# A change to a kernel

A Trainium2 kernel in raw Bass. Each change is traced through the code before it is run; then its result is given, and at the end why.

## The inputs

From the reference program:

~~~python
kernel_name = 'mk_conv_seq_d2_conv_nchw128_9ff37a'
~~~

The reference program's inputs, by name, type and shape:

~~~text
x: float32 [16, 128, 56, 56]
L0_conv_pos_w: float32 [128, 1, 3, 3]
L0_conv_pos_b: float32 [128]
L0_conv_ln1_g: float32 [128]
L0_conv_ln1_b: float32 [128]
L0_conv_qkv_w: float32 [128, 384]
L0_conv_qkv_b: float32 [384]
L0_conv_lepe_w: float32 [128, 1, 5, 5]
L0_conv_lepe_b: float32 [128]
L0_conv_wo_w: float32 [128, 128]
L0_conv_wo_b: float32 [128]
L0_conv_ln2_g: float32 [128]
L0_conv_ln2_b: float32 [128]
L0_conv_mlp_w1: float32 [128, 384]
L0_conv_mlp_b1: float32 [384]
L0_conv_mlp_w2: float32 [384, 128]
L0_conv_mlp_b2: float32 [128]
L1_conv_conv_w: float32 [128, 128, 3, 3]
L1_conv_conv_b: float32 [128]
L1_conv_gn_w: float32 [128]
L1_conv_gn_b: float32 [128]
L1_conv_in_proj_w: float32 [64, 16]
L1_conv_conv1d_w: float32 [32, 1, 4]
L1_conv_conv1d_b: float32 [32]
L1_conv_x_proj_w: float32 [33, 32]
L1_conv_dt_proj_w: float32 [32, 1]
L1_conv_dt_proj_b: float32 [32]
L1_conv_A_log: float32 [32, 16]
L1_conv_D: float32 [32]
L1_conv_out_proj_w: float32 [16, 32]
~~~

## The kernel

This version passes the check below. Parts that the changes do not touch are left out, as marked.

~~~python
from contextlib import ExitStack
import concourse.bass as bass
from concourse import mybir
FP32 = mybir.dt.float32
BF16 = mybir.dt.bfloat16
U32 = mybir.dt.uint32
ALU = mybir.AluOpType
ACT = mybir.ActivationFunctionType
AXX = mybir.AxisListType.X
IMGS, C, H, W = 16, 128, 56, 56
PIX = H * W
NWIN, WS = 7, 8
WPIX = WS * WS
P2 = NWIN * NWIN
STRIP = WS * W
# ... lines 16 to 19 left out
T, K, DI, NS, G = 8, 16, 32, 16, 4
# ... lines 21 to 23 left out
ONE = 1
TOK = T * C
HALF = NS // 2
NB = IMGS // G
EPS_LN, EPS_GN = 1e-6, 1e-5
_V = {}
def _columns():
    at = 0
# ... lines 32 to 38 left out
def layer0(nc, d, x3_dram, ys_dram):
    ctx = ExitStack()
    with ctx:
        def sb(name, shape, dt=FP32):
            return ctx.enter_context(nc.sbuf_tensor(name, shape, dt))
        sems = []
        def sem(name):
            sems.append(ctx.enter_context(nc.semaphore(name)))
            return sems[-1]
        bank = [ctx.enter_context(nc.psum_tensor(f"bank{i}", [C, 512], FP32)) for i in range(8)]
        vec = sb("vec", [C, NV])
        ident = sb("ident", [C, C])
# ... lines 51 to 89 left out
        VSLOTS = 4
# ... lines 91 to 95 left out
        s_gate = sem("s_gate")
# ... lines 97 to 127 left out
        s_o = sem("s_o")
# ... lines 129 to 152 left out
        LQ = 3
        LROWS = H // (LQ + 1)
        LEPES = LEPE_TAPS * LQ
        LEAD, BODY = 5, 8
# ... lines 157 to 257 left out
        def _(act):
# ... lines 259 to 277 left out
            def window(b, w, par, i=None):
# ... lines 279 to 286 left out
                if i is None or i < NW:
# ... lines 288 to 291 left out
                    for hp in range(2):
                        nc.scalar.activation(prob[:, u, hp], bank[u][:, 256 * hp:256 * hp + 256], ACT.Exp,
                                             bias=nmax[:, u, hp:hp + 1], accum_out=psums[:, u, hp:hp + 1]
                                             ).then_inc(s_p, 1)
            with act.Fori(0, NB) as bq:
                with act.Fori(0, G) as bg:
# ... lines 298 to 310 left out
                    for j in range(2):
                        nc.scalar.activation(qw[:, j], bank[0][:, j * 64:j * 64 + P2], ACT.Identity,
                                             bias=fb[:, j:j + 1], scale=1.0 / WPIX).then_inc(s_qwe, 1)
                    for w in range(LEAD):
                        window(b, w, w % 2, w)
                    def tap_multiply(dy, dx):
# ... lines 317 to 319 left out
                        nc.scalar.activation(product(dx), vpad[:, bass.ds(dy + LQ * LROWS, LROWS), dx:dx + W], ACT.Copy,
                                             scale=vec[:, bass.ds(dy * 5 + dx + _V["lepe_w"][0], 1)]).then_inc(s_lm, 1)
# ... lines 322 to 337 left out
                    for s in range(SN):
                        for j in range(MLP):
# ... lines 340 to 342 left out
                            nc.scalar.activation(hid[:, s % 2, j], bank[3 + j][:, 0:STRIP], ACT.Gelu,
                                                 bias=fb[:, 3 + j:4 + j]).then_inc(s_g, 1)
# ... lines 345 to 349 left out
                    for s in range(SN):
                        act.wait_ge(s_cv, ONE + b * SN + s + 1)
                        p = bank[s % 2]
                        at = s * STRIP
                        lo, up = slice(0, 64), slice(64, 128)
                        n = STRIP if s < SN - 1 else STRIP - WPIX
                        nc.scalar.activation(ysb[lo, at:at + n], p[lo, 0:n], ACT.Identity, bias=v("conv_b", rows=lo))
                        if n < STRIP:
                            nc.scalar.activation(ysb[up, 0:WPIX], p[lo, n:STRIP], ACT.Identity,
                                                 bias=v("conv_b", rows=lo))
                        nc.scalar.activation(ysb[up, WPIX + at:WPIX + at + STRIP], p[up, 0:STRIP], ACT.Identity,
                                             bias=v("conv_b", rows=up)).then_inc(s_ys, 1)
# ... lines 362 to 366 left out
        def _(dve):
# ... lines 368 to 377 left out
            def lepe(b, dy, dx, part):
                src = vpad[:, bass.ds(dy + part * LROWS, LROWS), dx:dx + W]
                dst = oacc[:, part * LROWS:(part + 1) * LROWS, :]
# ... lines 381 to 419 left out
            with dve.Fori(0, NB) as bq:
                with dve.Fori(0, G) as bg:
# ... lines 422 to 500 left out
                    for s in range(SN):
# ... lines 502 to 504 left out
                        nc.vector.scalar_tensor_tensor(out=xs, in0=bank[6 + s % 2][:, 0:STRIP], scalar=v("mb2"),
                                                       in1=xs, op0=ALU.add, op1=ALU.add).then_inc(s_x3, 1)
        @block.tensor
        def _(pe):
# ... lines 509 to 518 left out
            with pe.Fori(0, NB) as bq:
                with pe.Fori(0, G) as bg:
# ... lines 521 to 572 left out
                    def window(w, par, slot, at, i=None):
# ... lines 574 to 591 left out
                        if i is None or 2 <= i <= NW + 1:
                            u = par
                            pe.wait_ge(s_pte, ONE + n - 1)
                            pe.wait_ge(s_vs[slot], ONE + 16 * TOPK * (b * len(range(slot, NW, VSLOTS)) + at))
# ... lines 596 to 602 left out
                            m.then_inc(s_o, 1)
                        if i is None or 1 <= i <= NW:
# ... lines 605 to 608 left out
                            for hp in range(2):
                                for c in range(2):
                                    m = nc.tensor.transpose(bank[2 + u][:, C * (2 * hp + c):C * (2 * hp + c + 1)],
                                                            prob[:, u, hp, C * c:C * (c + 1)], ident[:, :])
# ... lines 613 to 615 left out
                    pe.sem_inc(s_gate, 1)
# ... lines 617 to 624 left out
                    def project(s):
                        if s >= 2:
                            pe.wait_ge(s_x2, ONE + b * SN + s - 1)
                        nc.tensor.matmul(bank[6 + s % 2][:, 0:STRIP], wo[:, :], strip_of(oacc, s),
                                         start=True, stop=False)
                        nc.tensor.matmul(bank[6 + s % 2][:, 0:STRIP], wo[:, :],
                                         att[:, NWIN * s:NWIN * (s + 1), :].rearrange("c w (y x) -> c y w x", y=WS),
                                         start=False, stop=True).then_inc(s_wo, 1)
# ... lines 633 to 635 left out
                    project(0)
                    project(1)
                    cen(0, 1)
                    for s in range(SN):
                        if s + 2 < SN:
                            project(s + 2)
# ... lines 642 to 663 left out
                    for s in range(SN):
# ... lines 665 to 667 left out
                        for k, (dy, dx) in enumerate(PTAPS):
# ... lines 669 to 672 left out
def sequences(nc, d, ys_dram, xr_dram):
    ctx = ExitStack()
    with ctx:
        def sb(name, shape, dt=FP32):
            return ctx.enter_context(nc.sbuf_tensor("b_" + name, shape, dt))
        sems = []
        def sem(name):
            sems.append(ctx.enter_context(nc.semaphore("b_" + name)))
            return sems[-1]
        acc = ctx.enter_context(nc.psum_tensor("b_acc", [C, TOK], FP32))
# ... lines 683 to 688 stand in the diff
        diag_d = sb("diag_d", [C, C])
        negA = sb("negA", [C, NS])
        wx = sb("wx", [C, C])
        wz = sb("wz", [C, C])
        wtap = sb("wtap", [C, 5, C])
        wze = sb("wze", [C, 2, C])
        wdt = sb("wdt", [C, C])
        dtw = sb("dtw", [C, C])
# ... lines 697 to 704 stand in the diff
        pre = sb("pre", [C, TOK])
# ... lines 706 to 712 stand in the diff
        bcs = sb("bcs", [3 * G * HALF, 2, 4, TOK], BF16)
# ... lines 714 to 729 stand in the diff
        s_xe = sem("xe")
        s_z = sem("z")
        s_ze = sem("ze")
        s_d = sem("d")
        s_pre = sem("pre")
        s_el = sem("el")
# ... lines 736 to 746 stand in the diff
        s_st = sem("st")
        s_yd = sem("yd")
        s_y = sem("y")
        s_ym = sem("ym")
        s_o = sem("o")
        s_oe = sem("oe")
        s_os = sem("os")
        def v(name, i=0, n=1):
            at = _V[name][0] + i
            return vec[:, at:at + n]
# ... lines 757 to 777 stand in the diff
                for i in range(2):
# ... lines 779 to 788 stand in the diff
                             (wbc, "xp_bc"), (wout, "w_out"), (pickf, "pick")):
                sp.dma_start(dst[:, :], d[src]).then_inc(s_w, 16)
            sp.dma_start(wtap[:, :, :], d["taps"]).then_inc(s_w, 16)
# ... lines 792 to 798 stand in the diff
                                     ).then_inc(s_bcs, 16)
            def store(n):
# ... lines 801 to 816 stand in the diff
            chunks(sp, body)
            store(NCH - 1)
            sp.wait_ge(s_os, ONE + 16 * NCH)
        @block.gpsimd
# ... lines 821 to 862 stand in the diff
            act.preload_act_table_set("natural_log_exp_and_others")
# ... lines 864 to 923 stand in the diff
                        act.wait_ge(s_st, ONE + 2 * STEPS * n - 2 * STEPS + STEPS * (h + 1))
                for i in states:
                    nc.scalar.activation(dA[:, h, i, :], dt[:, C:TOK], ACT.Exp,
                                         scale=negA[:, HALF * h + i:HALF * h + i + 1]).then_inc(s_a, 1)
            def evac(n):
                act.wait_ge(s_o, ONE + n + 1)
                act.wait_ge(s_os, ONE + 16 * n)
# ... lines 931 to 970 stand in the diff
            dve.wait_ge(s_w, ONE + 16 * N_W)
            nc.vector.memset(wze[:, :, :], 0.0).then_inc(s_p1, 1)
            dve.wait_ge(s_p1, ONE + 1)
            for i in range(5):
                nc.vector.tensor_tensor(out=wtap[:, i], in0=wtap[:, i], in1=wx[:, :], op=ALU.mult)
            nc.vector.tensor_copy(wze[0:64, 0], wz[0:64, :])
            nc.vector.tensor_copy(wze[64:128, 1], wz[64:128, :])
            nc.vector.tensor_scalar(out=diag_d[:, :], in0=ident[:, :], scalar1=v("D"), scalar2=None, op0=ALU.mult)
            nc.vector.tensor_tensor(out=wdt[:, :], in0=wdt[:, :], in1=dtw[:, :], op=ALU.mult).then_inc(s_p1, 1)
            def front(n):
# ... lines 981 to 1007 stand in the diff
                        dve.wait_ge(s_st, ONE + 2 * STEPS * n + STEPS * h + j)
                    now = hh[:, h, :, C * t:C * (t + 1)]
                    if j % 2 == 0:
                        nc.vector.tensor_tensor(out=tmp[:, :, :], in0=dA[:, h, :, C * (t - 1):C * t],
                                                in1=hh[:, h, :, C * (t - 1):C * t], op=ALU.mult).then_inc(s_st, 1)
                    else:
                        nc.vector.tensor_tensor(out=now, in0=tmp[:, :, :], in1=now, op=ALU.add).then_inc(s_st, 1)
                    for f in between.get(j, ()):
# ... lines 1016 to 1038 stand in the diff
            pe.wait_ge(s_w, ONE + 16 * N_W)
# ... lines 1040 to 1052 stand in the diff
                m = 4 - shift
                return nc.tensor.matmul(out[:, C * shift:], w, yT[:, 0:m, :].rearrange("c q m -> c (q m)"),
                                        start=start, stop=stop)
            def conv_even(n, k):
                if k == 0:
                    pe.wait_ge(s_te, ONE + n + 1)
                    pe.wait_ge(s_ze, ONE + 2 * n)
                m = pairs(misc[1], wtap[:, 4 - k], k, k == 0, k == 2)
                if k == 2:
                    m.then_inc(s_x, 1)
            def conv_odd(n, k):
                m = pairs(misc[0], wtap[:, 1 - k], k, k == 0, k == 1)
                if k == 1:
                    m.then_inc(s_x, 1)
            def steps(n, par, h):
                pe.wait_ge(s_xe, ONE + 2 * n + 2)
                nc.tensor.matmul(misc[1 - h][:, :], wdt[:, :],
                                 xc[:, par, 4 * h:4 * h + 4, :].rearrange("c t m -> c (t m)"),
                                 start=True, stop=True).then_inc(s_d, 1)
            def bc(n, par, h):
                pe.wait_ge(s_pre, ONE + 2 * n + h + 1)
# ... lines 1074 to 1093 stand in the diff
                    pe.wait_ge(s_ym, ONE + n)
                m = nc.tensor.matmul(acc[:, HT * j:HT * (j + 1)], diag_d[:, :],
                                     xc[:, par, 4 * j:4 * j + 4, :].rearrange("c t m -> c (t m)"),
                                     start=True, stop=False)
                if j == 1:
# ... lines 1099 to 1123 stand in the diff
            for k in range(2):
                conv_odd(0, k)
            for h in range(2):
                steps(0, 0, h)
# ... lines 1128 to 1191 stand in the diff
        def sb(name, shape, dt=FP32):
            return ctx.enter_context(nc.sbuf_tensor("c_" + name, shape, dt))
        sems = []
        def sem(name):
            sems.append(ctx.enter_context(nc.semaphore("c_" + name)))
            return sems[-1]
        red = [ctx.enter_context(nc.psum_tensor(f"c_red{i}", [C, 2], FP32)) for i in range(2)]
# ... lines 1199 to 1212 left out
        s_gate = sem("gate")
        s_w = sem("w")
        s_x = [sem("x0"), sem("x1")]
        s_st = sem("st")
# ... lines 1217 to 1228 left out
        def images(eng, body):
            with eng.Fori(0, NB) as q:
                for g in range(G):
                    body(q * G + g, q, g, g % 2)
        @block.sync
        def _(sp):
# ... lines 1235 to 1251 left out
        def _(pool):
            for x in sems:
                pool.sem_inc(x, ONE)
            pool.sem_inc(s_res, FREE)
            for x in s_out:
                pool.sem_inc(x, 32)
        @block.tensor
        def _(pe):
            pe.wait_ge(s_w, ONE + 16 * N_W)
            def body(b, q, g, u):
                pe.wait_ge(s_st, ONE + STATS * (b + 1))
# ... lines 1263 to 1265 left out
        def _(act):
# ... lines 1267 to 1272 left out
            def body(b, q, g, u):
                act.preload_act_table_set("natural_log_exp_and_others")
                act.wait_ge(s_m, ONE + 2 * b + 2)
                nc.scalar.activation(rs[:, u], var[:, u], ACT.Ln, bias=eps[:, 0:1], scale=-1.0).then_inc(s_ln, 1)
                act.wait_ge(s_ln, ONE + 2 * b + 1)
                nc.scalar.activation(rs[:, u], rs[:, u], ACT.Exp, scale=-0.5).then_inc(s_ln, 1)
# ... lines 1279 to 1287 left out
        def _(dve):
            dve.wait_ge(s_w, ONE + 16 * N_W)
            nc.vector.memset(eps[:, :], EPS_GN)
            def body(b, q, g, u):
                dve.wait_ge(s_x[u], ONE + 16 * LOADS * (2 * q + g // 2 + 1))
                for j in range(7):
                    nc.vector.bn_stats(out=stats[:, u, j, :], in_=xr[:, u, STRIP * j:STRIP * (j + 1)]
                                       ).then_inc(s_st, 1)
                dve.wait_ge(s_st, ONE + STATS * b + 7)
                dve.sem_inc(s_gate, 1)
                nc.vector.bn_aggr(out=mv[:, u], in_=stats[:, u].rearrange("c j k -> c (j k)")).then_inc(s_st, 1)
                dve.wait_ge(s_st, ONE + STATS * b + 8)
                nc.vector.scalar_tensor_tensor(out=mv[:, u, 1:2], in0=mv[:, u, 0:1], scalar=mv[:, u, 0:1],
                                               in1=mv[:, u, 1:2], op0=ALU.mult, op1=ALU.add).then_inc(s_st, 1)
# ... lines 1302 to 1308 left out
                nc.vector.tensor_tensor(out=sc[:, u], in0=rs[:, u], in1=v("gn_w"), op=ALU.mult).then_inc(s_sc, 1)
# ... lines 1310 to 1327 left out
def kernel(**inputs):
# ... lines 1329 to 1351 left out
    wx, wz = np.zeros((2, G, K, G, DI), f32), np.zeros((2, G, K, G, DI), f32)
# ... lines 1353 to 1357 left out
    pick = np.zeros((3, G, HALF, HALF, G, DI), f32)
    cw = a[L1 + "conv1d_w"][:, 0, :]
    for g in range(G):
# ... lines 1361 to 1369 left out
        for m in range(4):
            at = 1 + NS * (m // 2) + HALF * (m % 2)
# ... lines 1372 to 1397 left out
~~~

## The check

Each version is built for the chip and then run in the instruction-level simulator with its race detector on. The run must end, and the outputs must be finite and agree with the reference within bounds. A version can fail by a data race, a semaphore race, a deadlock, NaN or inf, wrong values, a read of memory that it has not written, or a refusal by the build. The simulator fills memory that was never written with NaN and refuses most reads of bytes that still belong to an earlier tile. The race detector takes semaphore waits and drains, with what follows from them, as order. Queue order serves between TensorE's matmuls and transposes, except in the row-tile case below; on another engine it does not order a compute instruction's write after an earlier compute instruction's read, whatever the distance. It also counts as data races, when nothing orders them, two engines on one PSUM bank and 32-partition quadrant, reads included; two matmuls from different row tiles of one tiling mode into one bank and quadrant; and two Pool instructions in which different Q7 cores both read or both write the same 16 partitions, the cores being counted from each operand's start partition. A wait on an engine's compute instruction covers its earlier compute instructions. Most reads of SBUF or PSUM bytes last written under another tensor's name are refused, padding included.

## Change 1, to the kernel above

~~~diff
--- before.py
+++ after.py
@@ -683,6 +683,7 @@
         rep = [ctx.enter_context(nc.psum_tensor(f"b_rep{i}", [C, TOK], FP32)) for i in range(2)]
         misc = [ctx.enter_context(nc.psum_tensor(f"b_misc{i}", [C, 512], FP32)) for i in range(2)]
         NCH = NB * CHUNKS
+        CREPS = 3
         HT = TOK // 2
         vec = sb("vec", [C, NV])
         ident = sb("ident", [C, C])
@@ -697,8 +698,8 @@
         wbc = sb("wbc", [C, C])
         wout = sb("wout", [C, G * K])
         pick = sb("pick", [3 * G * HALF, HALF, C], BF16)
+        nident = sb("nident", [C, C], BF16)
         yc = sb("yc", [C, G, CPX])
-        yr = sb("yr", [C, T, G, K])
         yT = sb("yT", [C, 4, C])
         xc = sb("xc", [C, 2, T, C])
         zs = sb("zs", [C, 2, T, C])
@@ -706,7 +707,6 @@
         sp_ = sb("sp", [C, TOK])
         dt = pre
         uu = sb("uu", [C, TOK])
-        bcf = sb("bcf", [C, TOK])
         hi = sb("hi", [C, TOK], BF16)
         mid = sb("mid", [C, TOK], BF16)
         lo = sb("lo", [C, TOK], BF16)
@@ -714,16 +714,14 @@
         dA = sb("dA", [C, 2, HALF, TOK - C])
         hh = sb("hh", [C, 2, HALF, TOK])
         tmp = sb("tmp", [C, HALF, C])
-        crep = sb("crep", [C, 2, TOK])
+        crep = sb("crep", [C, CREPS, TOK])
         ym = sb("ym", [C, TOK])
         pickf = ym[0:3 * G * HALF, :]
         xo = sb("xo", [C, G, CPX])
-        s_gate = sem("gate")
         s_w = sem("w")
         s_p1 = sem("p1")
         s_p2 = sem("p2")
         s_yc = sem("yc")
-        s_yr = sem("yr")
         s_t = sem("t")
         s_te = sem("te")
         s_x = sem("x")
@@ -736,11 +734,14 @@
         s_dt = sem("dt")
         s_u = sem("u")
         s_bc = sem("bc")
-        s_bce = sem("bce")
-        s_sp = sem("spl")
+        s_hi = sem("hi")
+        s_nhi = sem("nhi")
+        s_mid = sem("mid")
+        s_nmid = sem("nmid")
+        s_lo = sem("lo")
         s_bcs = sem("bcs")
         s_rep = sem("rep")
-        s_use = [sem("use0"), sem("use1")]
+        s_use = sem("use")
         s_ce = sem("ce")
         s_pm = sem("pm")
         s_a = sem("a")
@@ -757,21 +758,37 @@
         N_W = 10
         STEPS = 2 * (T - 1)
         block = ctx.enter_context(nc.Block())
-        def early(n):
-            return isinstance(n, int) and n < 2
         POOLED = (1, 3, 5, 6, 7)
-        def base_b(n, h):
-            return 0 if h == 0 and isinstance(n, int) and n == 0 else 32 * n - 8 + 16 * h
-        def base_c(n, h):
-            if h == 1 and isinstance(n, int) and n == NCH - 1:
-                return 32 * NCH - 8
-            return 32 * n + 16 * (1 + h)
-        def half_b(n, h):
-            return 0 if h == 0 and isinstance(n, int) and n == 0 else 16 * n - 4 + 8 * h
-        def half_c(n, h):
-            return 16 * NCH - 4 if h == 1 and isinstance(n, int) and n == NCH - 1 else 16 * n + 8 * (1 + h)
-        def products(n, h, q):
-            return len(POOLED) * (2 * n + h) + q
+        DIRECT = (0, 2, 4)
+        SLOTS = (("p", 0), ("p", 1), ("p", 2), ("b", 0), ("b", 1), ("b", 2), ("b", 3), ("b", 4), ("p", 3), ("b", 5),
+                 ("b", 6), ("b", 7), ("p", 4), ("d", 0), ("d", 1), ("d", 2))
+        AHEAD = 3
+        NP, ND = len(POOLED), len(DIRECT)
+        SUMMED = (1, 3, 0, 5, 2, 6, 4, 7)
+        def is_first(n):
+            return isinstance(n, int) and n == 0
+        def is_last(n):
+            return isinstance(n, int) and n == NCH
+        def before_end(n, left):
+            return not isinstance(n, int) or n + left < NCH
+        def held(n, h):
+            if is_first(n) and h == 0:
+                return [s for s, (kind, _) in enumerate(SLOTS) if kind == "b"]
+            if is_last(n):
+                return [s for s, (kind, _) in enumerate(SLOTS) if kind != "b"]
+            return list(range(len(SLOTS)))
+        def made(n, h, s):
+            before = 0 if is_first(n) and h == 0 else 32 * n + 16 * h - 8
+            return ONE + before + held(n, h).index(s) + 1
+        def taken(n, h, s):
+            before = 0 if is_first(n) and h == 0 else (HALF + ND) * (2 * n + h) - ND
+            return ONE + before + len([x for x in held(n, h) if x <= s and SLOTS[x][0] != "p"])
+        def copied(n, h, q):
+            return ONE + NP * (2 * n + h - 1) + q + 1
+        def pooled(n, h, q):
+            return ONE + NP * (2 * n + h - 1) + q + 1
+        def all_b(n, h):
+            return taken(n, h, SLOTS.index(("b", HALF - 1)))
         def chunks(eng, body):
             body(0, 0)
             with eng.Fori(0, (NCH - 4) // 2) as k:
@@ -779,10 +796,6 @@
                     body(k * 2 + i + 1, (i + 1) % 2)
             for n in range(NCH - 3, NCH):
                 body(n, n % 2)
-        def is_first(n):
-            return isinstance(n, int) and n == 0
-        def before_end(n, left):
-            return not isinstance(n, int) or n + left < NCH
         @block.sync
         def _(sp):
             for dst, src in ((vec, "vecs"), (ident, "ident"), (wx, "wx"), (wz, "wz"), (wdt, "xp_dt"), (dtw, "dt_w"),
@@ -792,7 +805,7 @@
             def load(n):
                 sp.dma_start(yc[:, :, :], ys_dram[bass.ds(n, 1)].rearrange("a c g p -> c (a g) p")).then_inc(s_yc, 16)
             def split(n, par):
-                sp.wait_ge(s_sp, ONE + 4 * n + 4)
+                sp.wait_ge(s_lo, ONE + 2 * n + 2)
                 for part, src in enumerate((hi, mid, lo)):
                     for m in range(4):
                         sp.dma_start(bcs[32 * part:32 * part + 32, par, m, :], src[32 * m:32 * m + 32, :]
@@ -801,16 +814,16 @@
                 sp.wait_ge(s_oe, ONE + n + 1)
                 sp.dma_start(xr_dram[bass.ds(n, 1)].rearrange("a c g p -> c (a g) p"), xo[:, :, :]).then_inc(s_os, 16)
             load(0)
-            sp.wait_ge(s_yr, ONE + 1)
+            sp.wait_ge(s_t, ONE + 1)
             load(1)
             split(0, 0)
             def body(n, par):
                 if before_end(n, 2):
-                    sp.wait_ge(s_yr, ONE + n + 2)
+                    sp.wait_ge(s_t, ONE + n + 2)
                     load(n + 2)
                 if before_end(n, 1):
                     if not is_first(n):
-                        sp.wait_ge(s_rep, ONE + base_c(n - 1, 1) + HALF)
+                        sp.wait_ge(s_rep, made(n, 0, SLOTS.index(("d", ND - 1))))
                     split(n + 1, 1 - par)
                 if not is_first(n):
                     store(n - 1)
@@ -821,42 +834,21 @@
         def _(pool):
             for x in sems:
                 pool.sem_inc(x, ONE)
-            def reorder(n):
-                pool.wait_ge(s_yc, ONE + 16 * n + 16)
-                pool.wait_ge(s_t, ONE + n)
-                pool.sem_inc(s_gate, 1)
-                nc.gpsimd.tensor_copy(yr[:, :, :, :], yc[:, :, :].rearrange("c g (t k) -> c t g k", k=K)
-                                      ).then_inc(s_yr, 1)
-            def front(n, par):
-                pool.wait_ge(s_sp, ONE + 4 * n + 1)
-                nc.gpsimd.tensor_tensor(out=bcf[:, :], in0=bcf[:, :], in1=hi[:, :], op=ALU.subtract).then_inc(s_sp, 1)
-                pool.wait_ge(s_sp, ONE + 4 * n + 3)
-                nc.gpsimd.tensor_tensor(out=lo[:, :], in0=bcf[:, :], in1=mid[:, :], op=ALU.subtract).then_inc(s_sp, 1)
-                pool.wait_ge(s_dt, ONE + n + 1)
-                if not is_first(n):
-                    for x in s_use:
-                        pool.wait_ge(x, ONE + half_b(n - 1, 1) + HALF // 2)
-                nc.gpsimd.tensor_tensor(out=uu[:, :], in0=dt[:, :], in1=xc[:, par].rearrange("c t m -> c (t m)"),
-                                        op=ALU.mult).then_inc(s_u, 1)
-            def states_out(n, h):
-                pool.wait_ge(s_st, ONE + 2 * STEPS * n + STEPS * (h + 1))
+            def products(n, h):
+                half = 1 - h
+                done = 2 * n + h
+                pool.wait_ge(s_st, ONE + STEPS * done)
                 for q, i in enumerate(POOLED):
-                    pool.wait_ge(s_ce, ONE + products(n, h, q) + 1)
-                    now = hh[:, h, i, :]
-                    nc.gpsimd.tensor_tensor(out=now, in0=crep[:, (h + q) % 2, :], in1=now, op=ALU.mult).then_inc(s_pm, 1)
-            reorder(0)
-            front(0, 0)
-            reorder(1)
+                    pool.wait_ge(s_ce, copied(n, h, q))
+                    now = hh[:, half, i, :]
+                    nc.gpsimd.tensor_tensor(out=now, in0=crep[:, q % CREPS, :], in1=now, op=ALU.mult
+                                            ).then_inc(s_pm, 1)
             def body(n, par):
                 if not is_first(n):
-                    states_out(n - 1, 1)
-                if before_end(n, 1):
-                    front(n + 1, 1 - par)
-                states_out(n, 0)
-                if before_end(n, 2):
-                    reorder(n + 2)
+                    products(n, 0)
+                products(n, 1)
             chunks(pool, body)
-            states_out(NCH - 1, 1)
+            products(NCH, 0)
         @block.scalar
         def _(act):
             act.wait_ge(s_w, ONE + 16 * N_W)
@@ -864,60 +856,58 @@
             nc.scalar.activation(negA[:, :], v("alog", 0, NS), ACT.Exp).then_inc(s_p2, 1)
             act.wait_ge(s_p2, ONE + 1)
             nc.scalar.activation(negA[:, :], negA[:, :], ACT.Copy, scale=-1.0)
+            nc.scalar.activation(nident[:, :], ident[:, :], ACT.Copy, scale=-1.0)
             nc.scalar.activation(pick[:, :, :].rearrange("k n c -> k (n c)"), pickf[:, :], ACT.Copy).then_inc(s_p2, 1)
             act.wait_ge(s_p2, ONE + 2)
             def turned(n):
                 act.wait_ge(s_t, ONE + n + 1)
                 nc.scalar.activation(yT[:, :, :].rearrange("c q m -> c (q m)"), misc[0][:, :], ACT.Copy).then_inc(s_te, 1)
             def copy_c(n, h, q):
-                i = POOLED[q]
-                act.wait_ge(s_rep, ONE + base_c(n, h) + i + 1)
-                if not (is_first(n) and h == 0 and q < 2):
-                    act.wait_ge(s_pm, ONE + products(n, h, q) - 1)
-                nc.scalar.activation(crep[:, (h + q) % 2, :], rep[i % 2][:, :], ACT.Copy).then_inc(s_ce, 1)
-                act.wait_ge(s_ce, ONE + products(n, h, q) + 1)
-                act.sem_inc(s_use[i % 2], 1)
-            def front(n, par, copy=lambda q: None):
+                slot = SLOTS.index(("p", q))
+                act.wait_ge(s_rep, made(n, h, slot))
+                if q >= CREPS:
+                    act.wait_ge(s_pm, pooled(n, h, q - CREPS))
+                elif not (is_first(n) and h == 1):
+                    act.wait_ge(s_pm, pooled(n, h, q) - NP + (NP - 1 - q) // CREPS * CREPS)
+                nc.scalar.activation(crep[:, q % CREPS, :], rep[slot % 2][:, :], ACT.Copy).then_inc(s_ce, 1)
+            def convolved(n, par):
                 for h in range(2):
                     act.wait_ge(s_x, ONE + 2 * n + h + 1)
-                    if h == 0 and not early(n):
+                    if h == 0 and not (isinstance(n, int) and n < 2):
                         act.wait_ge(s_yd, ONE + n - 1)
                     nc.scalar.activation(xc[:, par, h:T:2, :], misc[1 - h][:, :].rearrange("c (q m) -> c q m", m=C),
                                          ACT.Silu, bias=v("c1b")).then_inc(s_xe, 1)
+            def stepped(n):
                 for h in range(2):
-                    copy(h)
                     act.wait_ge(s_d, ONE + 2 * n + h + 1)
                     if h == 0:
                         act.wait_ge(s_u, ONE + n)
                     nc.scalar.activation(pre[:, HT * h:HT * (h + 1)], misc[1 - h][:, :], ACT.Identity, bias=v("dtb")
                                          ).then_inc(s_pre, 1)
-                for h in range(2):
-                    for q in ((2,), (3, 4))[h]:
-                        copy(q)
-                    act.wait_ge(s_bc, ONE + 2 * n + h + 1)
-                    if h == 0:
-                        act.wait_ge(s_sp, ONE + 4 * n)
-                    nc.scalar.activation(bcf[:, HT * h:HT * (h + 1)], misc[1 - h][:, :], ACT.Copy).then_inc(s_bce, 1)
-                act.wait_ge(s_bce, ONE + 2 * n + 2)
-                act.wait_ge(s_bcs, ONE + 16 * 12 * n)
-                nc.scalar.activation(hi[:, :], bcf[:, :], ACT.Copy).then_inc(s_sp, 1)
-                act.wait_ge(s_pre, ONE + 2 * n + 2)
-                nc.scalar.activation(sp_[:, :], pre[:, :], ACT.Abs).then_inc(s_el, 1)
-                act.preload_act_table_set("natural_log_exp_and_others")
-                act.wait_ge(s_el, ONE + 3 * n + 1)
-                nc.scalar.activation(sp_[:, :], sp_[:, :], ACT.Exp, scale=-1.0).then_inc(s_el, 1)
-                act.wait_ge(s_el, ONE + 3 * n + 2)
-                nc.scalar.activation(sp_[:, :], sp_[:, :], ACT.Ln, bias=1.0).then_inc(s_el, 1)
-                act.wait_ge(s_sp, ONE + 4 * n + 2)
-                nc.scalar.activation(mid[:, :], bcf[:, :], ACT.Copy).then_inc(s_sp, 1)
+            def part(n, h, dst, ready, done):
+                act.wait_ge(ready, ONE + 2 * n + h + 1)
+                if h == 0:
+                    act.wait_ge(s_bcs, ONE + 16 * 12 * n)
+                nc.scalar.activation(dst[:, HT * h:HT * (h + 1)], misc[1 - h][:, :], ACT.Copy).then_inc(done, 1)
+            def softplus(n, k):
+                if k == 0:
+                    act.wait_ge(s_pre, ONE + 2 * n + 2)
+                    act.wait_ge(s_dt, ONE + n)
+                    nc.scalar.activation(sp_[:, :], pre[:, :], ACT.Abs).then_inc(s_el, 1)
+                elif k == 1:
+                    act.wait_ge(s_el, ONE + 3 * n + 1)
+                    nc.scalar.activation(sp_[:, :], sp_[:, :], ACT.Exp, scale=-1.0).then_inc(s_el, 1)
+                else:
+                    act.wait_ge(s_el, ONE + 3 * n + 2)
+                    nc.scalar.activation(sp_[:, :], sp_[:, :], ACT.Ln, bias=1.0).then_inc(s_el, 1)
             def gates(n, par):
                 for h in range(2):
                     act.wait_ge(s_z, ONE + 2 * n + h + 1)
-                    if h == 0 and not early(n):
+                    if h == 0 and not (isinstance(n, int) and n < 2):
                         act.wait_ge(s_ym, ONE + n - 1)
                     nc.scalar.activation(zs[:, par, h:T:2, :], misc[h][:, :].rearrange("c (q m) -> c q m", m=C),
                                          ACT.Silu).then_inc(s_ze, 1)
-            def decay(n, h, states=range(HALF)):
+            def decay(n, h, states):
                 if 0 in states:
                     act.wait_ge(s_dt, ONE + n + 1)
                     if not is_first(n):
@@ -931,40 +921,60 @@
                 nc.scalar.activation(xo[:, :, :].rearrange("c g (t k) -> c t g k", t=T),
                                      misc[1][:, :].rearrange("c (t g k) -> c t g k", t=T, g=G), ACT.Copy
                                      ).then_inc(s_oe, 1)
+            def exp_set():
+                act.preload_act_table_set("natural_log_exp_and_others")
             turned(0)
-            front(0, 0)
-            decay(0, 0)
+            convolved(0, 0)
+            stepped(0)
+            exp_set()
+            for k in range(3):
+                softplus(0, k)
+            for dst, ready, done in ((hi, s_bc, s_hi), (mid, s_nhi, s_mid), (lo, s_nmid, s_lo)):
+                for h in range(2):
+                    part(0, h, dst, ready, done)
+            decay(0, 0, range(HALF))
             gates(0, 0)
             def body(n, par):
                 first, more = is_first(n), before_end(n, 1)
-                act.preload_act_table_set("natural_log_exp_and_others")
+                exp_set()
                 decay(n, 1, range(3))
                 if more:
                     turned(n + 1)
-                decay(n, 1, range(3, HALF))
-                copy = (lambda q: None) if first else (lambda q: copy_c(n - 1, 1, q))
+                if not first:
+                    copy_c(n, 0, 3)
+                decay(n, 1, range(3, 6))
+                if not first:
+                    copy_c(n, 0, 4)
+                decay(n, 1, range(6, HALF))
                 if more:
-                    front(n + 1, 1 - par, copy)
-                else:
-                    for q in range(len(POOLED)):
-                        copy(q)
-                copy_c(n, 0, 0)
-                if more:
-                    decay(n + 1, 0, range(2))
-                copy_c(n, 0, 1)
+                    convolved(n + 1, 1 - par)
+                    stepped(n + 1)
+                    exp_set()
+                    for h in range(2):
+                        part(n + 1, h, hi, s_bc, s_hi)
+                    for k in range(3):
+                        softplus(n + 1, k)
+                    for h in range(2):
+                        part(n + 1, h, mid, s_nhi, s_mid)
+                    for h in range(2):
+                        part(n + 1, h, lo, s_nmid, s_lo)
+                for q in range(AHEAD):
+                    copy_c(n, 1, q)
+                for q in range(AHEAD, NP):
+                    copy_c(n, 1, q)
                 if not first:
                     evac(n - 1)
-                for q in range(2, 4):
-                    if more:
-                        decay(n + 1, 0, range(2 * q - 2, 2 * q))
-                    copy_c(n, 0, q)
-                copy_c(n, 0, 4)
                 if more:
-                    decay(n + 1, 0, range(6, 8))
                     gates(n + 1, 1 - par)
+                    exp_set()
+                    decay(n + 1, 0, range(4))
+                for q in range(AHEAD):
+                    copy_c(n + 1, 0, q)
+                if more:
+                    decay(n + 1, 0, range(4, HALF))
             chunks(act, body)
-            for q in range(len(POOLED)):
-                copy_c(NCH - 1, 1, q)
+            for q in range(AHEAD, NP):
+                copy_c(NCH, 0, q)
             evac(NCH - 1)
         @block.vector
         def _(dve):
@@ -981,27 +991,33 @@
                 dve.wait_ge(s_el, ONE + 3 * n + 3)
                 nc.vector.scalar_tensor_tensor(out=dt[:, :], in0=pre[:, :], scalar=0.0, in1=sp_[:, :], op0=ALU.max,
                                                op1=ALU.add).then_inc(s_dt, 1)
+            def inputs(n, par):
+                dve.wait_ge(s_dt, ONE + n + 1)
+                dve.wait_ge(s_xe, ONE + 2 * n + 2)
+                nc.vector.tensor_tensor(out=uu[:, :], in0=dt[:, :], in1=xc[:, par].rearrange("c t m -> c (t m)"),
+                                        op=ALU.mult).then_inc(s_u, 1)
             def gate(n, par):
                 dve.wait_ge(s_y, ONE + NS * n + NS)
                 dve.wait_ge(s_ze, ONE + 2 * n + 2)
+                if not is_first(n):
+                    dve.wait_ge(s_o, ONE + n)
                 nc.vector.tensor_tensor(out=ym[:, :], in0=acc[:, :], in1=zs[:, par].rearrange("c t m -> c (t m)"),
                                         op=ALU.mult).then_inc(s_ym, 1)
-            ADDED = (0, 2, 1, 4, 3, 5, 6, 7)
             def states_in(n, h, i):
-                dve.wait_ge(s_rep, ONE + base_b(n, h) + i + 1)
+                slot = SLOTS.index(("b", i))
+                dve.wait_ge(s_rep, made(n, h, slot))
                 if not is_first(n):
-                    dve.wait_ge(s_y, ONE + NS * n - NS + HALF * h + ADDED.index(i) + 1)
-                nc.vector.tensor_tensor(out=hh[:, h, i, :], in0=rep[i % 2][:, :], in1=uu[:, :], op=ALU.mult
-                                        ).then_inc(s_use[i % 2], 1)
-            def states_out(n, h, i):
-                dve.wait_ge(s_rep, ONE + base_c(n, h) + i + 1)
-                nc.vector.tensor_tensor(out=hh[:, h, i, :], in0=rep[0][:, :], in1=hh[:, h, i, :], op=ALU.mult
-                                        ).then_inc(s_use[0], 1)
-            BETWEEN = ((0, 1), (2, 4), (4, 8))
+                    dve.wait_ge(s_y, ONE + NS * n - NS + HALF * h + SUMMED.index(i) + 1)
+                nc.vector.tensor_tensor(out=hh[:, h, i, :], in0=rep[slot % 2][:, :], in1=uu[:, :], op=ALU.mult
+                                        ).then_inc(s_use, 1)
+            def states_out(n, h, q):
+                slot = SLOTS.index(("d", q))
+                now = hh[:, 1 - h, DIRECT[q], :]
+                dve.wait_ge(s_rep, made(n, h, slot))
+                nc.vector.tensor_tensor(out=now, in0=rep[slot % 2][:, :], in1=now, op=ALU.mult).then_inc(s_use, 1)
             def recur(n, h, between):
                 dve.wait_ge(s_a, ONE + NS * n + HALF * (h + 1))
-                for x in s_use:
-                    dve.wait_ge(x, ONE + half_b(n, h) + HALF // 2)
+                dve.wait_ge(s_use, all_b(n, h))
                 for j in range(STEPS):
                     t = j // 2 + 1
                     if j > 0:
@@ -1016,23 +1032,29 @@
                         f()
                 dve.wait_ge(s_st, ONE + 2 * STEPS * n + STEPS * (h + 1))
             front(0)
+            inputs(0, 0)
             def body(n, par):
                 dve.wait_ge(s_u, ONE + n + 1)
                 for i in range(HALF):
                     states_in(n, 0, i)
-                recur(n, 0, {} if is_first(n) else
-                      {j: [lambda i=i: states_out(n - 1, 1, i)] for i, j in BETWEEN})
+                if not is_first(n):
+                    states_out(n, 0, 0)
+                    states_out(n, 0, 1)
+                recur(n, 0, {} if is_first(n) else {0: [lambda: states_out(n, 0, 2)]})
                 for i in range(HALF):
                     states_in(n, 1, i)
-                between = {j: [lambda i=i: states_out(n, 0, i)] for i, j in BETWEEN}
                 if not is_first(n):
-                    between[0] = [lambda: gate(n - 1, 1 - par)]
+                    gate(n - 1, 1 - par)
+                states_out(n, 1, 0)
+                states_out(n, 1, 1)
+                between = {0: [lambda: states_out(n, 1, 2)]}
                 if before_end(n, 1):
                     between[2] = [lambda: front(n + 1)]
+                    between[4] = [lambda: inputs(n + 1, 1 - par)]
                 recur(n, 1, between)
             chunks(dve, body)
-            for i, j in BETWEEN:
-                states_out(NCH - 1, 1, i)
+            for q in range(ND):
+                states_out(NCH, 0, q)
             gate(NCH - 1, (NCH - 1) % 2)
         @block.tensor
         def _(pe):
@@ -1040,13 +1062,12 @@
             pe.wait_ge(s_p1, ONE + 2)
             pe.wait_ge(s_p2, ONE + 2)
             def turn(n):
-                pe.wait_ge(s_yr, ONE + n + 1)
+                pe.wait_ge(s_yc, ONE + 16 * n + 16)
                 if not is_first(n):
                     pe.wait_ge(s_ze, ONE + 2 * n - 1)
-                pe.sem_inc(s_gate, 1)
                 for q in range(4):
                     m = nc.tensor.transpose(misc[0][:, C * q:C * (q + 1)],
-                                            yr[:, 2 * q:2 * q + 2].rearrange("c b g k -> c (b g k)"),
+                                            yc[:, :, 2 * K * q:2 * K * (q + 1)].rearrange("c g (b k) -> c b g k", k=K),
                                             ident[:, :])
                 m.then_inc(s_t, 1)
             def pairs(out, w, shift, start, stop):
@@ -1074,20 +1095,44 @@
                 nc.tensor.matmul(misc[1 - h][:, :], wbc[:, :],
                                  xc[:, par, 4 * h:4 * h + 4, :].rearrange("c t m -> c (t m)"),
                                  start=True, stop=True).then_inc(s_bc, 1)
+            def less(n, h, src, taken_, done):
+                pe.wait_ge(taken_, ONE + 2 * n + h + 1)
+                nc.tensor.matmul(misc[1 - h][:, :], nident[:, :], src[:, HT * h:HT * (h + 1)], start=False, stop=True,
+                                 skip_group_check=True).then_inc(done, 1)
             def gates(n, h, projected):
                 if h == 1 and projected:
                     pe.wait_ge(s_oe, ONE + n - 1)
                 else:
-                    pe.wait_ge(s_bce, ONE + 2 * n + 2)
+                    pe.wait_ge(s_lo, ONE + 2 * n + 2)
                 pairs(misc[h], wze[:, h], 0, True, True).then_inc(s_z, 1)
-            def repeat(n, par, c, h, i):
-                if not c and h == 0 and i == 0:
-                    pe.wait_ge(s_bcs, ONE + 192 * n + 192)
-                if not (is_first(n) and c == 0 and h == 0 and i < 2):
-                    pe.wait_ge(s_use[i % 2], ONE + (half_c if c else half_b)(n, h) + i // 2)
+            def repeat(n, par, h, s):
+                if s not in held(n, h):
+                    return
+                kind, q = SLOTS[s]
+                here = held(n, h)
+                if kind == "b":
+                    i, of, block_ = q, par, h
+                    if h == 0 and q == 0:
+                        pe.wait_ge(s_bcs, ONE + 192 * n + 192)
+                else:
+                    i = (POOLED if kind == "p" else DIRECT)[q]
+                    of, block_ = (par if h == 1 else 1 - par), 2 + (1 - h)
+                prior = [x for x in here if x < s and x % 2 == s % 2]
+                if prior:
+                    at, was = (n, h), prior[-1]
+                elif is_first(n) and h == 0:
+                    at = None
+                else:
+                    at = (n, 0) if h == 1 else (n - 1, 1)
+                    was = [x for x in held(*at) if x % 2 == s % 2][-1]
+                if at is not None:
+                    if SLOTS[was][0] == "p":
+                        pe.wait_ge(s_ce, copied(*at, SLOTS[was][1]))
+                    else:
+                        pe.wait_ge(s_use, taken(*at, was))
                 for j in range(2):
-                    m = nc.tensor.matmul(rep[i % 2][:, HT * j:HT * (j + 1)], pick[:, i],
-                                         bcs[:, par, 2 * c + h, HT * j:HT * (j + 1)], start=True, stop=True)
+                    m = nc.tensor.matmul(rep[s % 2][:, HT * j:HT * (j + 1)], pick[:, i],
+                                         bcs[:, of, block_, HT * j:HT * (j + 1)], start=True, stop=True)
                 m.then_inc(s_rep, 1)
             def skip(n, par, j):
                 if j == 0:
@@ -1099,25 +1144,21 @@
                     m.then_inc(s_yd, 1)
             def add(n, h, i):
                 if i in POOLED:
-                    pe.wait_ge(s_pm, ONE + products(n, h, POOLED.index(i)) + 1)
+                    pe.wait_ge(s_pm, pooled(n, h, POOLED.index(i)))
                 else:
-                    pe.wait_ge(s_use[0], ONE + half_c(n, h) + i // 2 + 1)
+                    pe.wait_ge(s_use, taken(n, h, SLOTS.index(("d", DIRECT.index(i)))))
                 for j in range(2):
-                    m = nc.tensor.matmul(acc[:, HT * j:HT * (j + 1)], ident[:, :], hh[:, h, i, HT * j:HT * (j + 1)],
-                                         start=False, stop=(h == 1 and i == HALF - 1))
+                    m = nc.tensor.matmul(acc[:, HT * j:HT * (j + 1)], ident[:, :],
+                                         hh[:, 1 - h, i, HT * j:HT * (j + 1)],
+                                         start=False, stop=(h == 0 and i == SUMMED[-1]))
                 m.then_inc(s_y, 1)
-            AFTER_C = ((), (), (0,), (), (2, 1), (), (4, 3), ())
-            AFTER_B = {1: 5, 3: 6, 5: 7}
-            def late(n, h, i):
-                if i in AFTER_B:
-                    add(n, h, AFTER_B[i])
-            def project(n, tokens):
+            def project(n):
                 pe.wait_ge(s_ym, ONE + n + 1)
-                for t in tokens:
+                pe.wait_ge(s_lo, ONE + 2 * min(n + 3, NCH) if isinstance(n, int) else ONE + 2 * n + 6)
+                for t in range(T):
                     m = nc.tensor.matmul(misc[1][:, G * K * t:G * K * (t + 1)], ym[:, C * t:C * (t + 1)], wout[:, :],
                                          start=True, stop=True)
-                    if t == T - 1:
-                        m.then_inc(s_o, 1)
+                m.then_inc(s_o, 1)
             turn(0)
             for k in range(3):
                 conv_even(0, k)
@@ -1128,64 +1169,73 @@
             for h in range(2):
                 bc(0, 0, h)
             for h in range(2):
+                less(0, h, hi, s_hi, s_nhi)
+            for h in range(2):
+                less(0, h, mid, s_mid, s_nmid)
+            for h in range(2):
                 gates(0, h, False)
             def body(n, par):
                 first, more = is_first(n), before_end(n, 1)
                 other = 1 - par
-                for i in range(HALF):
-                    repeat(n, par, 0, 0, i)
+                def after(i):
                     if not first:
-                        late(n - 1, 0, i)
-                    if more:
-                        if i == 6:
-                            turn(n + 1)
-                        if i == 7:
-                            conv_even(n + 1, 0)
-                for i in range(HALF):
-                    if not first:
-                        repeat(n - 1, other, 1, 1, i)
-                    if more:
-                        for k in range(2) if i < 2 else ():
-                            if i == 0:
-                                conv_even(n + 1, 1 + k)
-                            else:
-                                conv_odd(n + 1, k)
-                        if 2 <= i < 4:
-                            steps(n + 1, other, i - 2)
-                        if i in (5, 7):
-                            bc(n + 1, other, i // 2 - 2)
-                    if not first:
-                        for k in AFTER_C[i]:
-                            add(n - 1, 1, k)
-                for i in range(HALF):
-                    repeat(n, par, 0, 1, i)
-                    if not first:
-                        late(n - 1, 1, i)
-                for i in range(HALF):
-                    repeat(n, par, 1, 0, i)
-                    if i < 2:
-                        skip(n, par, i)
-                    for k in AFTER_C[i]:
-                        add(n, 0, k)
-                    if i == 3 and not first:
-                        pe.wait_ge(s_bce if more else s_ze, ONE + 2 * n + (3 if more else 2))
-                        project(n - 1, range(T))
-                    if more and i == 5:
-                        gates(n + 1, 0, False)
-                    if more and i == 7:
-                        gates(n + 1, 1, not first)
+                        add(n, 0, SUMMED[i])
+                for s in range(AHEAD, len(SLOTS)):
+                    repeat(n, par, 0, s)
+                    if more and s == 4:
+                        turn(n + 1)
+                    if more and s in (9, 10, 11):
+                        conv_even(n + 1, s - 9)
+                    if more and s in (12, 13):
+                        conv_odd(n + 1, s - 12)
+                after(0)
+                after(1)
+                if more:
+                    for h in range(2):
+                        steps(n + 1, other, h)
+                after(2)
+                after(3)
+                if more:
+                    for h in range(2):
+                        bc(n + 1, other, h)
+                after(4)
+                if more:
+                    for h in range(2):
+                        less(n + 1, h, hi, s_hi, s_nhi)
+                after(5)
+                after(6)
+                if more:
+                    for h in range(2):
+                        less(n + 1, h, mid, s_mid, s_nmid)
+                for s in range(AHEAD):
+                    repeat(n, par, 1, s)
+                after(7)
+                for s in range(AHEAD, len(SLOTS)):
+                    repeat(n, par, 1, s)
+                for j in range(2):
+                    skip(n, par, j)
+                add(n, 1, SUMMED[0])
+                add(n, 1, SUMMED[1])
+                if not first:
+                    project(n - 1)
+                add(n, 1, SUMMED[2])
+                if more:
+                    gates(n + 1, 0, False)
+                add(n, 1, SUMMED[3])
+                if more:
+                    gates(n + 1, 1, not first)
+                for i in SUMMED[4:7]:
+                    add(n, 1, i)
+                for s in range(AHEAD):
+                    repeat(n + 1, other, 0, s)
+                add(n, 1, SUMMED[7])
             chunks(pe, body)
-            last = NCH - 1
-            for i in AFTER_B:
-                late(last, 0, i)
-            for i in range(HALF):
-                repeat(last, last % 2, 1, 1, i)
-                for k in AFTER_C[i]:
-                    add(last, 1, k)
-            for i in AFTER_B:
-                late(last, 1, i)
-            pe.wait_ge(s_oe, ONE + last)
-            project(last, range(T))
+            for s in range(AHEAD, len(SLOTS)):
+                repeat(NCH, NCH % 2, 0, s)
+            for i in SUMMED:
+                add(NCH, 0, i)
+            pe.wait_ge(s_oe, ONE + NCH - 1)
+            project(NCH - 1)
 def normalise(nc, d, x3_dram, xr_dram, out):
     ctx = ExitStack()
     with ctx:
~~~

### Trace

1. Hunks in order.
- Adds `CREPS = 3` and bf16 `nident`. Drops `yr` and `bcf`; `crep` goes from 2 to 3 slots.
- Semaphores: gate, yr, bce, spl and use1 go; hi, nhi, mid, nmid and lo come; `s_use` becomes one.
- A `SLOTS` list of 16 replaces the base/half counters.
- SP waits move to `s_lo`, `s_t` and `made`.
- Pool keeps only `products`.
- ACT writes hi, mid and lo straight from `misc`, and its body is reordered.
- DVE takes over `uu` (`inputs`) and the three DIRECT products.
- PE transposes `yc` directly, gains `less`, and its repeats, adds and projects are reordered.

2. Space and names. Per partition, `yr` (2 KiB) and `bcf` (4 KiB) leave; `crep` gains 4 KiB and `nident` 256 B, so the total shrinks. PSUM stays at acc 2 + rep 4 + misc 2 = 8 banks. Semaphore names "hi" and "mid" match tensor names, but "yc" already names both kinds. Five semaphores leave and five come.

3. Counters. `made`: (0,0) holds 8 b slots, (0,1) starts at 32·0+16−8 = 8, (1,0) at 24, (NCH,0) at 32·NCH−8. The true total before (NCH,0) is 8+16(2·NCH−1), which is equal. `taken`: (0,1) starts at 11−3 = 8, (1,0) at 19, and DVE issues b0..b7, d0, d1, d2 in that order. `copied`/`pooled`: (0,1) starts at 0, five per group. ACT issues q 0..2 of (n+1,0) at the end of body n and 3, 4 in body n+1, so counts stay monotone. Each has one incrementing engine.

4. `crep` reuse. q=3 and 4 wait for `pooled(n,h,q-3)`. For q=0 the formula gives the previous group's q=3, for q=1 its q=4, for q=2 its q=2. These are the last users of slots 0, 1 and 2. The first group skips the wait because its slots are empty.

5. `rep` reuse. Slot s waits for the previous same-parity slot's reader. (0,0) slots 3 and 4 have no prior. (0,1) slot 0 takes slot 10 and slot 1 takes slot 11. At (NCH,0), slot 8 takes slot 2, 13 takes slot 1, 15 takes 13. Readers use `rep[slot % 2]` too, so no bank conflict is left.

6. `bcs` reuse. `split(n + 1, 1 - par)` waits for `made(n, 0, SLOTS.index(("d", ND - 1)))`, the last slot of (n,0). Its p and d slots read `1 - par`, block 3, and are the final readers of that buffer. New bytes are awaited at b0 with `ONE + 192 * n + 192`.

7. The split arithmetic. `bc` writes `misc[1-h]` with start=True; `less` adds −hi with start=False. Does anything clear the written bits between? Only the other bank's bc or less runs on `misc` in that stretch. The Trainium skill's PSUM page says a matmul without `first_mm` adds where the bit is set, so −hi is added. The chain s_bc, s_hi, s_nhi, s_mid, s_nmid, s_lo orders each read against each write. `nident` is written before the second `s_p2` increment, which PE awaits. Both operands of `less` are bf16 and PSUM is fp32.

8. The other `misc` users. `turn(n+1)` waits `s_ze` ≥ ONE+2n+1, `conv_even` ≥ ONE+2n+2. `project(n-1)` waits `s_lo` at ONE+2n+4, the end of the n+1 split. In the last body `min` gives ONE+2·NCH, satisfied before ACT reads `gates(NCH-1,1)` from `misc[1]`; the old `s_ze` wait is gone. Is that a race? PE's slot 10 of (NCH−1,0) has waited `copied(NCH-1,0,3)`, an ACT instruction later than those gates, and a wait covers earlier ones. It closes. `gates(n+1,1)` waits `s_oe` for `evac(n-1)`.

9. `uu`, `dt`, `xc`. DVE queue order does not protect a write after a read. `inputs(n+1)` overwrites `uu` after `recur` waits `all_b(n,1)`, so the reads are complete. `stepped(n+1)` overwrites `pre`=`dt` after `s_u` ≥ ONE+n+1 and `s_d`; `s_d` follows `s_xe`, which covers ACT's own decay reads. `front(n+1)` follows `s_el`. `convolved(n)` rewrites `xc[par]` after `s_yd` for skip(n−2); DVE's read by inputs(n−2) was covered by stepped(n−1)'s `s_u` wait. `softplus` now waits `s_dt` before rewriting `sp_`.

10. `hh`, `acc`, `ym`. `states_in(n,h,i)` waits for the add at `SUMMED.index(i)`; per-body adds are (n,0) then (n,1), so half 1 of chunk n−1 ends at 16n. Pool's `STEPS * done` gives 30(2n+1) for half 0 and 60n for half 1, matching `recur`. `skip(n)` waits `s_ym` for gate(n−1). `gate` adds `dve.wait_ge(s_o, ONE + n)`, protecting `ym` from the previous project.

11. Deadlock, middle body n. PE slots 0..2 of (n,0) were issued in body n−1. Slots 3..9 need copies 1 and 2 and b reads, and `conv_even` behind slot 9 needs `turned(n+1)`. ACT's copy 3 needs slot 8 and Pool q=0, whose `s_st` comes from recur(n−1,1). Slots 13..15 need d reads before recur(n,0), which needs decay(n,0) from ACT's body n−1. Then steps, bc and less alternate with ACT's stepped and parts. Slots 0..2 of (n,1) feed ACT copies after lo. gate(n−1) needs only adds placed before slot 3 of (n,1). Slot 15 follows d0. project, evac, gates, front(n+1) and decay(n+1,0) then follow, and slot 2 of (n+1,0) gets its copy. No cycle appears.

12. First and last. In body 0, `repeat` skips p and d slots of (0,0) while turn(1) and convs still run. After the chunks, ACT copies q=3 and 4, DVE does three d products, and PE issues the rest plus eight adds; SP stores after evac. `load(n+2)` waits for turn(n+1), the only reader of `yc`.

13. The direct transpose. `yc[:, :, 2K*q:...]` viewed as c b g k has 2·4·16 = 128 columns in the old t, g, k order. Dim 0 steps one row; three free dims remain. The printed `project` in the first layer passes a three-free-dim moving operand to matmul, though transposes there have one. `pe.sem_inc(s_gate, 1)` is gone, but the `s_yc` and `s_ze` waits still stand before the transposes. Whether the builder restricts this operand is not shown by any printed line.

14. Weighing. Every buffer handover closes on a printed wait. The riskiest new access is the last-body `project` into `misc[1]`, closed by the slot-10 `s_ce` wait. What remains is the builder's view of the strided transpose. The forecast is a pass.

Verdict before the run: it passes the check (chance of passing: 77 in 100).

### Result

The version was refused by the build.

~~~text
AssertionError: matmul: the stationary operand (lhsT) lowers to [[512, 128], [16, 2], [128, 4], [1, 16]], which must be a [K, M] pattern with exactly one free dimension (got 4 dims including the partition dim); slice or rearrange lhsT so its free dims merge (the compiler back end: "RHS AP can only have one free dimension")
  line 1376, in program: sequences(nc, d, ys_dram.rearrange("q j c g p -> (q j) c g p"), xr_dram)
  line 1059, in sequences: @block.tensor
  line 1162, in _: turn(0)
  line 1069, in turn: m = nc.tensor.transpose(misc[0][:, C * q:C * (q + 1)],
~~~

## Trying a fix

The message refuses the data operand of `nc.tensor.transpose` in `turn(0)`: it is lhsT, the stationary operand, and may have one free dimension. `yc` has rows of 512 elements in g, t, k order, so `yc[:, :, 2 * K * q:2 * K * (q + 1)]` viewed as c b g k steps [16, 2], [128, 4], [1, 16]; these do not merge. Change 1 set this off by dropping `yr`, whose t, g, k order made each slice one run. Step 13 compared it with a matmul's moving operand. A repair must put each block's 128 columns together in b, g, k order, which `wze` and `wtap` expect. Loading `yc` in that order, one DMA per g, keeps the direct transpose and needs neither Pool copy nor second buffer. No other printed stationary operand in `sequences` has this slip.

~~~diff
--- before.py
+++ after.py
@@ -700,5 +700,5 @@
         pick = sb("pick", [3 * G * HALF, HALF, C], BF16)
         nident = sb("nident", [C, C], BF16)
-        yc = sb("yc", [C, G, CPX])
+        yc = sb("yc", [C, T, G, K])
         yT = sb("yT", [C, 4, C])
         xc = sb("xc", [C, 2, T, C])
@@ -804,5 +804,8 @@
             sp.dma_start(wtap[:, :, :], d["taps"]).then_inc(s_w, 16)
             def load(n):
-                sp.dma_start(yc[:, :, :], ys_dram[bass.ds(n, 1)].rearrange("a c g p -> c (a g) p")).then_inc(s_yc, 16)
+                for g in range(G):
+                    sp.dma_start(yc[:, :, g, :],
+                                 ys_dram[bass.ds(n, 1), :, g, :].rearrange("a c (t k) -> c (a t) k", k=K)
+                                 ).then_inc(s_yc, 16)
             def split(n, par):
                 sp.wait_ge(s_lo, ONE + 2 * n + 2)
@@ -1063,10 +1066,10 @@
             pe.wait_ge(s_p2, ONE + 2)
             def turn(n):
-                pe.wait_ge(s_yc, ONE + 16 * n + 16)
+                pe.wait_ge(s_yc, ONE + 16 * G * n + 16 * G)
                 if not is_first(n):
                     pe.wait_ge(s_ze, ONE + 2 * n - 1)
                 for q in range(4):
                     m = nc.tensor.transpose(misc[0][:, C * q:C * (q + 1)],
-                                            yc[:, :, 2 * K * q:2 * K * (q + 1)].rearrange("c g (b k) -> c b g k", k=K),
+                                            yc[:, 2 * q:2 * q + 2].rearrange("c b g k -> c (b g k)"),
                                             ident[:, :])
                 m.then_inc(s_t, 1)
~~~

Each transpose now reads 128 adjacent elements in the order `yr` had, so lhsT has one free dimension. The four loads write disjoint bytes, and `turn` waits for all of their increments, 16 * G per chunk; `load(n + 2)` still follows `turn(n + 1)`, so no later increment can fill an earlier count. The space is unchanged. The new risk is the builder's view of the indexed DRAM source; a fault hidden behind the refusal, in the new `less` or the reordered bodies, weighs more. Chance of passing: 73 in 100.

The patched version failed with a semaphore race.

~~~text
SemaphoreRace: Activation (I-4573) waits for semaphore $165 b_d >= 2, which can be met by Pool (I-4311) (incremented it to 1), PE (I-6434) (incremented it to 2) and also by PE (I-6434) (incremented it to 2), PE (I-6436) (incremented it to 3): on hardware the wait may pass after either.
~~~

### A second try, on top of the first

The refusal is gone; the build now reaches a race it hid. ACT's `stepped(0)` waits for `s_d` >= 2, meant as Pool's start increment plus the first `steps(0, 0, 0)` matmul. Both PE increments, I-6434 and I-6436, can meet it without Pool's. Pool raises the semaphores in the order of `sems`, where `s_d` follows `s_ze`; PE's waits before `steps` reach only as far as `s_ze`, so nothing puts PE's increments of `s_d` after Pool's. Formerly `turn` waited for `s_yr`, raised by a Pool copy after the whole loop; change 1 removed it. PE needs that order back. `s_os` is declared last, and its store increments depend on later PE work. One PE wait for it covers every start increment, and ACT, DVE and SP follow through `s_t`.

~~~diff
--- before.py
+++ after.py
@@ -1065,4 +1065,5 @@
             pe.wait_ge(s_p1, ONE + 2)
             pe.wait_ge(s_p2, ONE + 2)
+            pe.wait_ge(s_os, ONE)
             def turn(n):
                 pe.wait_ge(s_yc, ONE + 16 * G * n + 16 * G)
~~~

Only Pool can bring `s_os` to ONE before PE passes, because `store(0)` needs `evac(0)` and so `project(0)`. After that wait all of Pool's start increments precede every PE increment and what hangs on it, so `s_d`, `s_bc` and the new split semaphores cannot be met without them. Pool waits for nothing inside its loop, so no deadlock arises. What weighs is a later race or wrong order in the rewritten bodies, which this early stop may still hide. Chance of passing: 77 in 100.

The patched version passed the check.

The run confirms both mends together; the first alone met the race, the second was not run alone, and the patched version was not run on a chip. The patch cures the refusal for the check and orders Pool's start increments before PE's work. Each chunk's load becomes four DMAs with runs of 16 elements. A PE wait on a Pool signal sent after the loop would serve too. "the build now reaches a race" is wrong: the build went through, and the race detector stopped the version.

## Why change 1 failed

The rule, exactly one free dimension for the stationary operand, comes from the first message; the Trainium skill's TensorE page makes a transpose a matmul with the data as one operand and the identity as the other. To merge with k, g would have to step 16; it steps 128. Before the change, Pool's `reorder` kept the operand legal.

The same copy hid a second rule: a wait for at least a count is safe only if no increment left out of that count can stand in for one in it. Such an increment must come after the wait, or after the increments that the wait counted. PE's second `steps` matmul came after neither ACT's wait nor Pool's start increment. The wait for `s_yr` had put all of Pool's loop before PE's first transpose.

On a chip. The build refuses this version, so no program exists and nothing reaches a chip.

The trace in hindsight. Step 13 stood at the right line and counted "three free dims remain", then compared the operand with a moving one: "passes a three-free-dim moving operand to matmul". It never asked which side a transpose's data takes. It left the builder's view open, and step 14 still forecast a pass.

The printed code gave signs. The other stationary operands in view, such as `wo[:, :]`, `prob[:, u, hp, C * c:C * (c + 1)]` and `ym[:, C * t:C * (t + 1)]`, have one free dim, and the first kernel spent a Pool copy and a buffer on making `yr` so. These are hints; the rule itself is stated only by the message.

The trace named no second fault, and there was one. Step 3 says "Each has one incrementing engine", but Pool also raises every semaphore by `ONE`. No step asked what orders those start increments once `s_yr` is gone. Step 14's "Every buffer handover closes on a printed wait" looks at buffers and passes over them. With `s_yr` gone, PE's waits up to `s_ze` were printed, and so was the order of the `sem` lines, in which `s_d` comes later.

Step 10 is also wrong in its numbers. With T = 8, `STEPS = 2 * (T - 1)` is 14, so Pool waits for 14(2n+1) and 28n above `ONE`, not 30(2n+1) and 60n. The match with `recur` still holds. Step 1 says DVE takes over the three DIRECT products, but DVE's `states_out` already made those of 0, 2 and 4 before the change; only `uu` moved to it. Step 11 says slots 13..15 need d reads, but by `prior` slot 13 waits for the read of b7, slot 14 for copy 4, and only slot 15 for a d read, that of d0.

To carry over. When a change drops a reordering copy and feeds the strided view straight to a TensorE transpose, treat the data as the stationary operand and merge its steps and counts by hand: more than one free dim left means a refusal by the build. Then ask what else the dropped copy's semaphore ordered, the start increments of its engine included.
